# A change to a kernel

A Trainium2 kernel in Tile for eight cores. Each change is traced through the code before it is run; then its result is given, and at the end why.

## The inputs

From the reference program:

~~~python
kernel_name = 'mk_cond_seq_d1_seqx_r2_8a3083'
~~~

The reference program's inputs, by name, type and shape, before any split over the cores:

~~~text
x: bfloat16 [2, 2048, 512]
cond_1024: bfloat16 [2, 512]
L0_cond_g1: bfloat16 [512]
L0_cond_g2: bfloat16 [512]
L0_cond_w_qkv: bfloat16 [512, 1536]
L0_cond_b_qkv: bfloat16 [1536]
L0_cond_w_ao: bfloat16 [512, 512]
L0_cond_b_ao: bfloat16 [512]
L0_cond_w_fc: bfloat16 [512, 4096]
L0_cond_b_fc: bfloat16 [4096]
L0_cond_w_fo: bfloat16 [2048, 512]
L0_cond_b_fo: bfloat16 [512]
L0_cond_w_t1: bfloat16 [512, 1024]
L0_cond_b_t1: bfloat16 [1024]
L0_cond_w_t2: bfloat16 [512, 2048]
L0_cond_b_t2: bfloat16 [2048]
~~~

## The kernel

This version passes the check below.

~~~python
import numpy as np
import concourse.bass as bass
from concourse import mybir
from contextlib import ExitStack
F32 = mybir.dt.float32
F32R = mybir.dt.float32r
BF = mybir.dt.bfloat16
AF = mybir.ActivationFunctionType
ALU = mybir.AluOpType
AX = mybir.AxisListType
P = 128
T = 2048
D = 512
HD = 32
EPS = float(np.finfo(np.float32).eps)
SCALE = 1.0 / float(np.sqrt(HD))
PRE = "L0_cond_"
def input_shard_spec():
    return {"x": ("core_a", None, None), "cond_1024": ("core_a", None)}
def _rope_tables():
    inv = 1.0 / 10000.0 ** (np.arange(0, HD, 2, dtype=np.float32) / np.float32(HD))
    ang = inv[:, None].astype(np.float32) * np.arange(T, dtype=np.float32)[None, :]
    cos = np.repeat(np.cos(ang), 2, axis=0)
    sin = np.repeat(np.sin(ang), 2, axis=0)
    sin[0::2] *= -1.0
    tab = np.stack([np.tile(cos, (4, 1)), np.tile(sin, (4, 1))], axis=1)
    return np.ascontiguousarray(tab, np.float32)
def kernel(tc, ins, outs):
    with ExitStack() as es:
        _body(tc, ins, outs, es)
def _body(tc, ins, outs, es):
    nc = tc.nc
    w = {k[len(PRE):]: v for k, v in ins.items() if k.startswith(PRE)}
    x, cond, out = ins["x"], ins["cond_1024"], outs[0]
    tab_d = nc.inline_tensor(_rope_tables(), name="rope_tab")
    eye = np.eye(P, dtype=np.float32)
    cst_d = nc.inline_tensor(np.ascontiguousarray(np.stack([eye, eye[np.arange(P) ^ 1]], axis=1)), name="cst_tab")
    GROUPS = [list(range(8))]
    ET = mybir.EngineType
    s1p = es.enter_context(tc.tile_pool(name="s1p", bufs=3, space=bass.MemoryType.PSUM))
    fp = es.enter_context(tc.tile_pool(name="fp", bufs=1, space=bass.MemoryType.PSUM))
    s2p = es.enter_context(tc.tile_pool(name="s2p", bufs=3, space=bass.MemoryType.PSUM))
    accp = es.enter_context(tc.tile_pool(name="accp", bufs=1, space=bass.MemoryType.PSUM))
    keep = es.enter_context(tc.tile_pool(name="keep", bufs=1))
    def FB(shape=(P, 512), dt=F32, name="ft"):
        return fp.tile(list(shape), dt, tag="F", name=name)
    def S1B(shape=(P, 512), dt=F32, name="s1"):
        return s1p.tile(list(shape), dt, tag="S1", name=name)
    def S2B(shape=(P, 512), dt=F32, name="s2"):
        return s2p.tile(list(shape), dt, tag="S2", name=name)
    rot = [0]
    def R3(shape=(P, 512), dt=F32, name="r3"):
        rot[0] += 1
        return FB(shape, dt, name) if rot[0] % 4 == 0 else S1B(shape, dt, name)
    def R6(shape=(P, 512), dt=F32, name="r6"):
        rot[0] += 1
        return S2B(shape, dt, name) if rot[0] % 2 == 0 else S1B(shape, dt, name)
    ident = keep.tile([P, P], BF, name="ident")
    oneh = keep.tile([P, 4, P], F32R, name="oneh")
    perm = keep.tile([P, P], F32R, name="perm")
    ones = keep.tile([P, P], F32R, name="ones")
    qT = keep.tile([P, T], F32R, name="qT")
    kT = keep.tile([P, T], F32R, name="kT")
    V = keep.tile([P, 16, 4, 33], BF, name="V")
    wfc = keep.tile([P, 4, 4096], BF, name="wfc")
    wao = keep.tile([P, 4, D], BF, name="wao")
    xown = keep.tile([P, 4, D], BF, name="xown")
    bao = keep.tile([P, D], BF, name="bao")
    vrow = keep.tile([P, P], BF, name="vrow")
    vecs = keep.tile([P, 72], F32, name="vecs")
    ab = keep.tile([P, 16], F32, name="ab")
    bfo = keep.tile([P, D], BF, name="bfo")
    mh = keep.tile([P, 4], F32, name="mh")
    atp = es.enter_context(tc.tile_pool(name="atp", bufs=2))
    wk4 = es.enter_context(tc.tile_pool(name="wk4", bufs=4))
    pro_es = ExitStack()
    pro = pro_es.enter_context(tc.tile_pool(name="pro", bufs=1))
    pro2 = pro_es.enter_context(tc.tile_pool(name="pro2", bufs=2))
    man = tc.manual_schedule(engines={ET.PE, ET.Activation, ET.DVE})
    man.__enter__()
    cst = pro.tile([P, 2, P], F32, name="cst")
    xnat = pro.tile([P, 16, D], BF, name="xnat")
    wt1 = pro.tile([P, 4, 1024], BF, tag="wt1", name="wt1")
    wt2 = [pro.tile([P, 4, 1024], BF, tag="wt2", name="wt2a"), None]
    wraw = pro.tile([P, 4, 3, P], BF, name="wraw")
    brow = pro.tile([P, P], BF, name="brow")
    tab = pro.tile([P, 2, T], F32, name="tab")
    def row(ap):
        return ap.rearrange("(a p) -> a p", p=P)
    def xblk(b):
        nc.sync.dma_start(out=xnat[:, 4 * b:4 * b + 4, :], in_=x[0, b * 512:(b + 1) * 512, :].rearrange("(t p) d -> p t d", p=P))
    nc.vector.memset(vrow[:], 0.0)
    nc.vector.memset(brow[:], 0.0)
    xblk(0)
    nc.scalar.dma_start(out=wt1[:, 0:2, :], in_=w["w_t1"][0:256, :].rearrange("(a p) f -> p a f", p=P))
    nc.sync.dma_start(out=cst[:], in_=cst_d[:, :, :])
    nc.sync.dma_start(out=vrow[0:4, :], in_=row(cond[0, :]))
    nc.scalar.dma_start(out=wt1[:, 2:4, :], in_=w["w_t1"][256:512, :].rearrange("(a p) f -> p a f", p=P))
    xblk(1)
    nc.sync.dma_start(out=vrow[4:12, :], in_=row(w["b_t1"][:]))
    nc.gpsimd.dma_start(out=vrow[12:28, :], in_=row(w["b_t2"][:]))
    nc.gpsimd.dma_start(out=vrow[28:32, :], in_=row(w["g1"][:]))
    nc.gpsimd.dma_start(out=vrow[32:36, :], in_=row(w["g2"][:]))
    nc.gpsimd.dma_start(out=vrow[36:68, :], in_=row(w["b_fc"][:]))
    nc.scalar.dma_start(out=wt2[0][:, 0:2, :], in_=w["w_t2"][0:256, 0:1024].rearrange("(a p) f -> p a f", p=P))
    xblk(2)
    nc.scalar.dma_start(out=wt2[0][:, 2:4, :], in_=w["w_t2"][256:512, 0:1024].rearrange("(a p) f -> p a f", p=P))
    xblk(3)
    pid = nc.sync.partition_id()
    hg = pid % 4
    nc.sync.dma_start(out=brow[0:3, :], in_=w["b_qkv"][:].rearrange("(c x) -> c x", c=3)[:, bass.ds(hg * 128, 128)])
    for c in range(3):
        nc.sync.dma_start(out=wraw[:, :, c, :],
                          in_=w["w_qkv"][:, bass.ds(hg * 128 + c * 512, 128)].rearrange("(a p) f -> p a f", p=P))
    for b in range(4):
        nc.sync.dma_start(out=tab[:, :, b * 512:(b + 1) * 512], in_=tab_d[:, :, b * 512:(b + 1) * 512])
    nc.sync.dma_start(out=xown[:], in_=x[0, :, :].rearrange("(c j p) d -> p c j d", j=4, p=P)[:, :, bass.ds(hg, 1), :].rearrange("p c o d -> p c (o d)"))
    nc.sync.dma_start(out=wao[:], in_=w["w_ao"][:, :].rearrange("(a p) f -> p a f", p=P))
    nc.sync.dma_start(out=bao[:], in_=w["b_ao"][:].rearrange("(o f) -> o f", o=1).partition_broadcast(P))
    nc.sync.dma_start(out=bfo[:], in_=w["b_fo"][:].rearrange("(o f) -> o f", o=1).partition_broadcast(P))
    for a in range(4):
        nc.sync.dma_start(out=wfc[:, a, :], in_=w["w_fc"][a * P:(a + 1) * P, :])
    nc.gpsimd.memset(mh[:], -0.5)
    nc.gpsimd.memset(V[:, :, :, 32:33], 1.0)
    mxs = []
    for i in range(2):
        t = keep.tile([P, 4, P], BF, name=f"mx{i}")
        nc.gpsimd.memset(t[:], 0.0)
        mxs.append(t)
    nc.vector.memset(ones[:].bitcast(F32), 1.0)
    nc.gpsimd.memset(oneh[:].bitcast(F32), 0.0)
    for h in range(4):
        nc.gpsimd.memset(oneh[32 * h:32 * h + 1, h, :].bitcast(F32), 1.0)
    nc.vector.tensor_copy(out=ident[:], in_=cst[:, 0, :])
    nc.vector.tensor_copy(out=perm[:], in_=cst[:, 1, :])
    xT = pro.tile([P, 4, T], F32R, name="xT")
    ssq = pro.tile([P, 16], F32, name="ssq")
    rr = pro.tile([P, 16], F32, name="rr")
    rhi = pro.tile([P, 16], BF, name="rhi")
    rlo = pro.tile([P, 16], F32, name="rlo")
    sqj = pro.tile([P, D], BF, name="sqj")
    def xn_stats(b):
        for t in range(4 * b, 4 * b + 4):
            nc.scalar.activation(sqj[:], xnat[:, t, :], AF.Square, scale=1.0 / float(np.sqrt(D)), accum_out=ssq[:, t:t + 1])
        s = slice(4 * b, 4 * b + 4)
        nc.gpsimd.tensor_scalar_add(out=rr[:, s], in0=ssq[:, s], scalar1=EPS)
        nc.gpsimd.tensor_tensor(out=rr[:, s], in0=rr[:, s], in1=mh[:], op=ALU.pow)
    def xn_diag(b):
        s = slice(4 * b, 4 * b + 4)
        nc.vector.tensor_copy(out=rhi[:, s], in_=rr[:, s])
        nc.vector.tensor_tensor(out=rlo[:, s], in0=rr[:, s], in1=rhi[:, s], op=ALU.subtract)
        dg = pro2.tile([P, 4, 2, P], BF, name="dg")
        for t in range(4):
            nc.vector.tensor_scalar_mul(out=dg[:, t, 0, :], in0=ident[:], scalar1=rr[:, 4 * b + t:4 * b + t + 1])
            nc.vector.tensor_scalar_mul(out=dg[:, t, 1, :], in0=ident[:], scalar1=rlo[:, 4 * b + t:4 * b + t + 1])
        return dg
    def xn_mm(b, dg, split):
        for a in range(4):
            pt = R6()
            for t in range(4):
                for i in range(2):
                    nc.tensor.matmul(pt[:, t * P:(t + 1) * P], lhsT=xnat[:, 4 * b + t, a * P:(a + 1) * P], rhs=dg[:, t, i, :],
                                     start=(t == 0 and i == 0), stop=(i == 1), skip_group_check=True)
            dst = xT[:, a, b * 512:(b + 1) * 512]
            if split and a % 2 == 0:
                nc.scalar.activation(dst, pt[:], AF.Copy)
            else:
                nc.vector.tensor_copy(out=dst, in_=pt[:])
    xn_stats(0)
    xn_stats(1)
    dg0 = xn_diag(0)
    vt = FB((P, P), BF, "vt")
    nc.tensor.transpose(vt[:], vrow[:], ident[:])
    nc.vector.tensor_copy(out=vecs[:], in_=vt[:, 0:72])
    condT = pro.tile([P, 4], BF, name="condT")
    nc.vector.tensor_copy(out=condT[:], in_=vecs[:, 0:4])
    xn_mm(0, dg0, 0)
    dg1 = xn_diag(1)
    xn_stats(2)
    t1 = FB((P, 8), F32, "t1")
    for o in range(8):
        for a in range(4):
            nc.tensor.matmul(t1[:, o:o + 1], lhsT=wt1[:, a, o * P:(o + 1) * P], rhs=condT[:, a:a + 1],
                             start=(o == 0 and a == 0), stop=(a == 3), skip_group_check=True)
    u = pro.tile([P, 8], F32, name="u")
    nc.vector.tensor_tensor(out=u[:], in0=t1[:], in1=vecs[:, 4:12], op=ALU.add)
    eg = pro.tile([P, 4], F32, name="eg")
    nc.scalar.activation(eg[:], u[:, 4:8], AF.Exp, scale=-1.0)
    nc.vector.tensor_scalar_add(out=eg[:], in0=eg[:], scalar1=1.0)
    sg = pro.tile([P, 4], F32, name="sg")
    nc.vector.reciprocal(out=sg[:], in_=eg[:])
    hid = pro.tile([P, 4], F32, name="hid")
    nc.vector.tensor_tensor(out=hid[:], in0=u[:, 0:4], in1=u[:, 4:8], op=ALU.mult)
    nc.vector.tensor_tensor(out=hid[:], in0=hid[:], in1=sg[:], op=ALU.mult)
    hl = pro.tile([P, 4, 2], BF, name="hl")
    nc.vector.tensor_copy(out=hl[:, :, 0], in_=hid[:])
    nc.vector.tensor_tensor(out=hl[:, :, 1], in0=hid[:], in1=hl[:, :, 0], op=ALU.subtract)
    xn_mm(1, dg1, 1)
    xn_stats(3)
    dg2 = xn_diag(2)
    tp = pro.tile([P, 16], F32, name="tp")
    def t2_mm(half, t2, os_):
        for o in os_:
            for a in range(4):
                nc.tensor.matmul(t2[:, o, :], lhsT=wt2[half][:, a, o * P:(o + 1) * P], rhs=hl[:, a, :],
                                 start=(o == 0 and a == 0), stop=(a == 3), skip_group_check=True)
    def t2_fin(half, t2):
        t2s = pro.tile([P, 8, 2], F32, name=f"t2s{half}")
        nc.vector.tensor_copy(out=t2s[:], in_=t2[:])
        hsl = slice(8 * half, 8 * half + 8)
        nc.vector.tensor_tensor(out=tp[:, hsl], in0=t2s[:, :, 0], in1=t2s[:, :, 1], op=ALU.add)
        nc.vector.tensor_tensor(out=tp[:, hsl], in0=tp[:, hsl], in1=vecs[:, 12 + 8 * half:20 + 8 * half], op=ALU.add)
        b0 = 8 * half
        nc.vector.scalar_tensor_tensor(out=ab[:, b0:b0 + 4], in0=tp[:, b0 + 4:b0 + 8], scalar=1.0,
                                       in1=vecs[:, 28 + 4 * half:32 + 4 * half], op0=ALU.add, op1=ALU.mult)
        nc.vector.tensor_copy(out=ab[:, b0 + 4:b0 + 8], in_=tp[:, b0:b0 + 4])
    t2 = FB((P, 8, 2), F32, "t2")
    t2_mm(0, t2, range(8))
    t2_fin(0, t2)
    wt2[1] = pro.tile([P, 4, 1024], BF, tag="wt2", name="wt2b")
    nc.sync.dma_start(out=wt2[1][:], in_=w["w_t2"][:, 1024:2048].rearrange("(a p) f -> p a f", p=P))
    xn_mm(2, dg2, 1)
    dg3 = xn_diag(3)
    wsc = pro.tile([P, 4, 3, P], F32R, name="wsc")
    for a in range(4):
        if a % 2 == 0:
            nc.scalar.activation(wsc[:, a, :, :], wraw[:, a, :, :], AF.Copy, scale=ab[:, a:a + 1])
        else:
            nc.vector.tensor_scalar_mul(out=wsc[:, a, :, :], in0=wraw[:, a, :, :], scalar1=ab[:, a:a + 1])
    sh2 = pro.tile([P, 4, 2], F32R, name="sh2")
    nc.vector.tensor_copy(out=sh2[:], in_=ab[:, 4:8].unsqueeze(2).to_broadcast([P, 4, 2]))
    w0 = pro.tile([P, 4, 3, P], F32R, name="w0")
    nc.vector.tensor_copy(out=w0[:], in_=wraw[:])
    bt = FB((P, P), BF, "bt")
    nc.tensor.transpose(bt[:], brow[:], ident[:])
    cqk = pro.tile([P, 3], F32, name="cqk")
    nc.vector.tensor_copy(out=cqk[:], in_=bt[:, 0:3])
    xn_mm(3, dg3, 1)
    cps = FB((P, 3, 2), F32, "cps")
    for c in range(3):
        for a in range(4):
            nc.tensor.matmul(cps[:, c, :], lhsT=w0[:, a, c, :], rhs=sh2[:, a, :], start=(c == 0 and a == 0), stop=(a == 3),
                             skip_group_check=True)
    nc.vector.tensor_tensor(out=cqk[:], in0=cps[:, :, 0], in1=cqk[:], op=ALU.add)
    kqt = []
    def raw_half(ci, b, p, half):
        for a in (2 * half, 2 * half + 1):
            nc.tensor.matmul(p[:], lhsT=wsc[:, a, ci, :], rhs=xT[:, a, b * 512:(b + 1) * 512], start=(a == 0), stop=(a == 3))
    def raw(ci, b, p=None):
        if p is None:
            p = R3(name="raw")
            raw_half(ci, b, p, 0)
        raw_half(ci, b, p, 1)
        if ci == 0 and b:
            if not kqt:
                kqt.append(pro.tile([P, 3, 512], F32R, tag="wt1", name="kqt"))
            ks = kqt[0][:, b - 1, :]
        else:
            ks = pro2.tile([P, 512], F32R, name="ks")
        nc.scalar.activation(ks[:], p[:], AF.Identity, bias=cqk[:, ci:ci + 1])
        return ks
    def rope(ci, b, ks, fast, late=False):
        p = FB(name="rotp") if late else R3(name="rotp")
        nc.tensor.matmul(p[:], lhsT=perm[:], rhs=ks[:], start=True, stop=True)
        bs = slice(b * 512, (b + 1) * 512)
        dst = (qT, kT)[ci][:, bs]
        ta = pro2.tile([P, 512], F32, name="ta")
        tb = pro2.tile([P, 512], F32, name="tb")
        eng = nc.vector if fast else nc.gpsimd
        eng.tensor_tensor(out=ta[:], in0=ks[:].bitcast(F32), in1=tab[:, 0, bs], op=ALU.mult)
        nc.vector.tensor_tensor(out=tb[:], in0=p[:], in1=tab[:, 1, bs], op=ALU.mult)
        eng.tensor_tensor(out=dst, in0=ta[:], in1=tb[:], op=ALU.add)
    def vraw(b):
        p = R3(name="raw")
        for a in range(4):
            nc.tensor.matmul(p[:], lhsT=wsc[:, a, 2, :], rhs=xT[:, a, b * 512:(b + 1) * 512], start=(a == 0), stop=(a == 3))
        vs = pro2.tile([P, 512], BF, name="vs")
        nc.scalar.activation(vs[:], p[:], AF.Identity, bias=cqk[:, 2:3])
        return vs
    def vtr(b, vs):
        p = R3((P, 4, P), BF, name="vtp")
        for t in range(4):
            nc.tensor.transpose(p[:, t, :], vs[:, t * P:(t + 1) * P], ident[:])
        nc.scalar.activation(V[:, 4 * b:4 * b + 4, :, 0:32], p[:].rearrange("p t (h d) -> p t h d", h=4), AF.Copy)
    units = [(c, hp) for c in range(4) for hp in range(2)]
    NU = len(units)
    NS = 16 * NU
    mts = {}
    pms = {}
    def s1_mm(n, hi, ap):
        u, r = divmod(n, 16)
        c, hp = units[u]
        j, kc = divmod(r, 4)
        h = 2 * hp + hi
        col = c * 512 + j * P
        nc.tensor.matmul(ap, lhsT=qT[32 * h:32 * h + 32, col:col + P],
                         rhs=kT[32 * h:32 * h + 32, kc * 512:(kc + 1) * 512], start=True, stop=True, tile_position=(32 * h, 0))
    def s1_red(n, hi, t):
        u, r = divmod(n, 16)
        j, kc = divmod(r, 4)
        if u not in pms:
            pms[u] = wk4.tile([P, 4, 4, 2], F32, name="pm")
        pm = pms[u]
        if hi is None:
            nc.vector.tensor_reduce(out=pm[:, j, kc, :], in_=t[:], axis=AX.X, op=ALU.max)
        else:
            nc.vector.tensor_reduce(out=pm[:, j, kc, hi:hi + 1], in_=t[:], axis=AX.X, op=ALU.max)
    def mx_make(u):
        hp = units[u][1]
        mxv = mxs[hp][:, :, :].rearrange("p j (h d) -> p j h d", d=32)[:, :, 2 * hp:2 * hp + 2, 0]
        nc.vector.tensor_reduce(out=mxv, in_=pms[u][:].rearrange("p j k h -> p j h k"), axis=AX.X, op=ALU.max)
    def mt_make(u):
        hp = units[u][1]
        mt = atp.tile([P, 512], F32R, name="mt")
        tpm = S1B((P, 4, P), BF, "tpm")
        for j in range(4):
            nc.tensor.transpose(tpm[:, j, :], mxs[hp][:, j, :], ident[:])
        nc.vector.tensor_scalar_mul(out=mt[:], in0=tpm[:].rearrange("p a b -> p (a b)"), scalar1=-1.0)
        mts[u] = mt
    def s1_pre(j, kc):
        n = 4 * j + kc
        ts = [R6(), R6()]
        for hi in range(2):
            s1_mm(n, hi, ts[hi][:])
        for hi in range(2):
            s1_red(n, hi, ts[hi])
    kq = raw(0, 0)
    k0 = raw(1, 0)
    rope(0, 0, kq, True)
    k1 = raw(1, 1)
    rope(1, 0, k0, True)
    k2 = raw(1, 2)
    rope(1, 1, k1, False)
    s1_pre(0, 0)
    s1_pre(1, 0)
    k3 = raw(1, 3)
    rope(1, 2, k2, False)
    s1_pre(2, 0)
    s1_pre(3, 0)
    rope(1, 3, k3, False)
    vs = None
    for kc in range(1, 4):
        for j in range(4):
            s1_pre(j, kc)
            if j == 0:
                vs = vraw(kc - 1)
            if j == 2:
                vtr(kc - 1, vs)
    mx_make(0)
    kqs = {1: raw(0, 1), 2: raw(0, 2)}
    mt_make(0)
    vs = vraw(3)
    kqs[3] = raw(0, 3)
    vtr(3, vs)
    now = [0]
    later = []
    pools = {}
    def ffn_steps(c, recv):
        wk = pools["wk"]
        wfo = pools["wfo"]
        def FT(shape=(P, 512), dt=F32, name="ft"):
            if now[0] < NS + 2:
                return FB(shape, dt, name)
            rot[0] += 1
            i = rot[0] % 7
            if i == 6:
                return FB(shape, dt, name)
            return S1B(shape, dt, name) if i % 2 else S2B(shape, dt, name)
        xb = wk.tile([P, D], F32, name="xb")
        nc.gpsimd.tensor_tensor(out=xb[:], in0=xown[:, c, :], in1=bao[:], op=ALU.add)
        loc = wk.tile([P, 4, P], BF, name="loc")
        nc.gpsimd.tensor_copy(out=loc[:], in_=recv[:, bass.ds(goff, 4), :])
        yield now[0] + 7
        pt = FT((P, 4, P), BF, "ptr")
        for a in range(4):
            nc.tensor.transpose(pt[:, a, :], loc[:, a, :], ident[:])
        at = wk.tile([P, 4, P], BF, name="at")
        nc.scalar.activation(at[:], pt[:], AF.Copy)
        yield now[0] + 2
        pp = FT((P, D), F32, "pp")
        for a in range(4):
            heavy[0] = 1
            nc.tensor.matmul(pp[:], lhsT=at[:, a, :], rhs=wao[:, a, :], start=(a == 0), stop=(a == 3))
            if a == 1:
                yield now[0] + 1
        x2 = wk.tile([P, D], F32, name="x2")
        nc.vector.tensor_tensor(out=x2[:], in0=pp[:], in1=xb[:], op=ALU.add)
        junk = wk.tile([P, D], BF, name="junk")
        ss = wk.tile([P, 1], F32, name="ss")
        nc.scalar.activation(junk[:], x2[:], AF.Square, scale=1.0 / float(np.sqrt(D)), accum_out=ss[:])
        rs = wk.tile([P, 1], F32, name="rs")
        nc.gpsimd.tensor_scalar_add(out=ss[:], in0=ss[:], scalar1=EPS)
        nc.gpsimd.tensor_tensor(out=rs[:], in0=ss[:], in1=mh[:, 0:1], op=ALU.pow)
        z = wk.tile([P, D], BF, name="z")
        nc.gpsimd.tensor_scalar_mul(out=z[:], in0=x2[:], scalar1=rs[:])
        x2b = wk.tile([P, D], F32, name="x2b")
        nc.gpsimd.tensor_tensor(out=x2b[:], in0=x2[:], in1=bfo[:], op=ALU.add)
        yield now[0] + 3
        pz = FT((P, 4, P), BF, "pz")
        for a in range(4):
            nc.tensor.transpose(pz[:, a, :], z[:, a * P:(a + 1) * P], ident[:])
        hT = wk.tile([P, 4, P], BF, name="hT")
        for a in range(4):
            nc.scalar.activation(hT[:, a, :], pz[:, a, :], AF.Identity, scale=ab[:, 8 + a:9 + a], bias=ab[:, 12 + a:13 + a])
        yield now[0] + 2
        yT = wk.tile([P, 16, P], BF, name="yT")
        for f in range(8):
            pf = FT((P, 4, P), F32, "pf")
            for gate in range(2):
                heavy[0] = 1
                for i in range(2):
                    col = (1 - gate) * 2048 + (2 * f + i) * P
                    nc.tensor.matmul(pf[:, 2 * gate + i, :], lhsT=vrow[:], rhs=ident[:, 36 + col // P:37 + col // P].to_broadcast([P, P]),
                                     start=(i == 0 and gate == 0), stop=False, skip_group_check=True)
                    for a in range(4):
                        nc.tensor.matmul(pf[:, 2 * gate + i, :], lhsT=wfc[:, a, col:col + P], rhs=hT[:, a, :],
                                         start=False, stop=(a == 3), skip_group_check=True)
                if gate == 0:
                    yield now[0] + 1
            th = wk.tile([P, 2, P], F32, name="th")
            vv = wk.tile([P, 2, P], F32, name="vv")
            yo_ = yT[:, 2 * f:2 * f + 2, :]
            if now[0] >= NS + 2:
                nc.scalar.activation(th[:], pf[:, 0:2, :], AF.Tanh, scale=0.5)
                nc.vector.scalar_tensor_tensor(out=vv[:], in0=th[:], scalar=1.0, in1=pf[:, 0:2, :], op0=ALU.add, op1=ALU.mult)
                nc.vector.scalar_tensor_tensor(out=yo_, in0=vv[:], scalar=0.5, in1=pf[:, 2:4, :], op0=ALU.mult, op1=ALU.mult)
            else:
                gu = wk.tile([P, 4, P], F32, name="gu")
                nc.scalar.activation(gu[:], pf[:], AF.Copy)
                def finish_y(th=th, vv=vv, gu=gu, yo_=yo_):
                    nc.scalar.activation(th[:], gu[:, 0:2, :], AF.Tanh, scale=0.5)
                    nc.gpsimd.tensor_tensor(out=vv[:], in0=gu[:, 0:2, :], in1=gu[:, 2:4, :], op=ALU.mult)
                    nc.gpsimd.tensor_scalar(out=th[:], in0=th[:], scalar1=0.5, scalar2=0.5, op0=ALU.mult, op1=ALU.add)
                    nc.gpsimd.tensor_tensor(out=yo_, in0=vv[:], in1=th[:], op=ALU.mult)
                later.append(finish_y)
            yield now[0] + (1 if f < 7 else 3)
        po = FT((P, D), F32, "po")
        for n in range(16):
            heavy[0] = 1
            nc.tensor.matmul(po[:], lhsT=yT[:, n, :], rhs=wfo[:, n, :], start=(n == 0), stop=(n == 15))
            if n % 3 == 2:
                yield now[0] + 1
        yo = wk.tile([P, D], BF, name="yo")
        nc.vector.tensor_tensor(out=yo[:], in0=po[:], in1=x2b[:], op=ALU.add)
        allo = pools["late"].tile([P, 8, D], BF, name="allo")
        with tc.collective(replica_groups=GROUPS, shared_outs=[allo[:]], sems=1) as cc:
            inc = cc.remote_dma_broadcast_einops(allo[:], yo[:], remote_sem=cc.sems[0], repeat="R p f -> S p R f")
            cc.wait_inc(cc.sems[0], inc, acquire=[allo[:]])
        for b in range(2):
            nc.sync.dma_start(out=out[b, c * 512:(c + 1) * 512, :].rearrange("(j p) d -> p j d", p=P), in_=allo[:, 4 * b:4 * b + 4, :])
    def late_pro():
        t2 = FB((P, 8, 2), F32, "t2")
        for q in range(4):
            t2_mm(1, t2, range(2 * q, 2 * q + 2))
            yield now[0] + 1
        t2_fin(1, t2)
        for b in range(1, 4):
            rope(0, b, kqs[b], False, True)
            yield now[0] + 2
    bg = [[late_pro(), 2]]
    heavy = [0]
    def bg_step():
        heavy[0] = 0
        for e in list(bg):
            if e[1] > now[0]:
                continue
            try:
                e[1] = next(e[0])
            except StopIteration:
                bg.remove(e)
                if "wk" not in pools:
                    pro_es.close()
                    wk = es.enter_context(tc.tile_pool(name="wk", bufs=2, reuse_waits="tile"))
                    late = es.enter_context(tc.tile_pool(name="late", bufs=1, reuse_waits="tile"))
                    wfo = late.tile([P, 16, D], BF, name="wfo")
                    for a in range(4):
                        nc.sync.dma_start(out=wfo[:, 4 * a:4 * a + 4, :],
                                          in_=w["w_fo"][a * 512:(a + 1) * 512, :].rearrange("(c p) f -> p c f", p=P))
                    pools.update(wk=wk, late=late, wfo=wfo)
            return
    gp_pid = nc.gpsimd.partition_id()
    goff = (gp_pid // 4) * 4
    pes = {}
    accs = {}
    sends = {}
    def pv(g):
        u, kt = divmod(g, 16)
        c, hp = units[u]
        if kt == 0:
            accs[u] = accp.tile([P, 8, 33], F32, name="acc")
        acc = accs[u]
        pe = pes.pop(g)
        for hi in range(2):
            for j in range(4):
                nc.tensor.matmul(acc[:, hi * 4 + j, :], lhsT=pe[:, hi, j * P:(j + 1) * P], rhs=V[:, kt, 2 * hp + hi, :],
                                 start=(kt == 0 and hi == 0 and j == 0), stop=(kt == 15), skip_group_check=True)
        if kt < 15:
            return
        if hp == 0:
            sends[c] = atp.tile([P, 8, P], BF, name="send")
        send = sends[c]
        rc = atp.tile([P, 8, 1], F32, name="rc")
        nc.vector.reciprocal(out=rc[:], in_=acc[:, :, 32:33])
        for hi in range(2):
            h = 2 * hp + hi
            nc.vector.tensor_tensor(out=send[:, 0:4, 32 * h:32 * h + 32], in0=acc[:, 4 * hi:4 * hi + 4, 0:32],
                                    in1=rc[:, 4 * hi:4 * hi + 4, :].to_broadcast([P, 4, 32]), op=ALU.mult)
        if hp == 1:
            nc.gpsimd.tensor_copy(out=send[:, 4:8, :], in_=send[:, 0:4, :])
            recv = atp.tile([P, 8, P], BF, name="recv")
            with tc.collective(replica_groups=GROUPS, shared_outs=[recv[:]], sems=1) as cc:
                inc = cc.remote_dma_broadcast_einops(recv[:], send[:], remote_sem=cc.sems[0], rearrange="R P S F -> S P R F")
                cc.wait_inc(cc.sems[0], inc, acquire=[recv[:]])
            bg.append([ffn_steps(c, recv), now[0]])
    sched = {g: [] for g in range(NS)}
    for uu in range(NU):
        if uu + 1 < NU:
            todo = list(range(16 * (uu + 1) + (0 if uu < 2 else 3), 16 * (uu + 2)))
            for i, n in enumerate(todo):
                sched[16 * uu + i * 13 // len(todo)].append(n)
        if uu + 3 < NU:
            for i in range(3):
                sched[16 * uu + 13 + i].append(16 * (uu + 3) + i)
    for g in range(NS):
        now[0] = g
        u, kt = divmod(g, 16)
        c, hp = units[u]
        mt = mts[u]
        ns = sched[g]
        S1T = S1B
        s2 = [S2B(), S2B()]
        pad = heavy[0] == 0 or g < 32 or NS - 16 <= g < NS - 13
        hs = [2 * hp, 2 * hp + 1]
        reds = []
        def s1_go(n, hi):
            t = S1T()
            s1_mm(n, hi, t[:])
            reds.append((n, hi, t))
        for hi, h in enumerate(hs):
            if pad:
                nc.tensor.matmul(s2[hi][:], lhsT=oneh[:, h, :], rhs=mt[:], start=True, stop=False)
            else:
                nc.tensor.matmul(s2[hi][:], lhsT=ones[32 * h:32 * h + 1, :], rhs=mt[32 * h:32 * h + 1, :], start=True, stop=False,
                                 tile_position=(32 * h, 0))
        if ns and not pad:
            s1_go(ns[0], 0)
        for hi, h in enumerate(hs):
            nc.tensor.matmul(s2[hi][:], lhsT=kT[32 * h:32 * h + 32, kt * P:(kt + 1) * P],
                             rhs=qT[32 * h:32 * h + 32, c * 512:(c + 1) * 512], start=False, stop=True, tile_position=(32 * h, 0))
        if ns and pad:
            s1_go(ns[0], 0)
        if ns:
            s1_go(ns[0], 1)
        for n in ns[1:]:
            s1_go(n, 0)
            s1_go(n, 1)
        pe = wk4.tile([P, 2, 512], BF, name="pe")
        for hi in range(2):
            nc.scalar.activation(pe[:, hi, :], s2[hi][:], AF.Exp, scale=SCALE)
        pes[g] = pe
        for fn in later:
            fn()
        later.clear()
        for r in reds:
            s1_red(*r)
        if kt == 12 and u + 1 < NU:
            mx_make(u + 1)
        if g >= 2:
            pv(g - 2)
        if kt == 13 and u + 1 < NU:
            mt_make(u + 1)
        bg_step()
    for g in (NS - 2, NS - 1):
        now[0] = g + 2
        for fn in later:
            fn()
        later.clear()
        pv(g)
        bg_step()
    while bg:
        now[0] += 1
        bg_step()
    man.__exit__(None, None, None)
~~~

## The check

Each version is built for the chip and then run in the instruction-level simulator with its race detector on. The run must end, and the outputs must be finite and agree with the reference within bounds. A version can fail by a data race, a semaphore race, a deadlock, NaN or inf, wrong values, a read of memory that it has not written, or a refusal by the build. The simulator fills memory that was never written with NaN and refuses most reads of bytes that still belong to an earlier tile. Tile gives a tile its slot at its first write; tiles of one tag take their slots in the order in which the code first writes them, while other ready work may be reordered; a deadlock over slots is found when the kernel is built.

## Change 1, to the kernel above

~~~diff
--- before.py
+++ after.py
@@ -406,27 +406,31 @@
         yT = wk.tile([P, 16, P], BF, name="yT")
         for f in range(8):
             pf = FT((P, 4, P), F32, "pf")
+            tail = now[0] >= NS + 2
             for gate in range(2):
                 heavy[0] = 1
                 for i in range(2):
                     col = (1 - gate) * 2048 + (2 * f + i) * P
-                    nc.tensor.matmul(pf[:, 2 * gate + i, :], lhsT=vrow[:], rhs=ident[:, 36 + col // P:37 + col // P].to_broadcast([P, P]),
-                                     start=(i == 0 and gate == 0), stop=False, skip_group_check=True)
+                    if tail:
+                        nc.tensor.matmul(pf[:, 2 * gate + i, :], lhsT=vrow[:], rhs=ident[:, 36 + col // P:37 + col // P].to_broadcast([P, P]),
+                                         start=(i == 0 and gate == 0), stop=False, skip_group_check=True)
                     for a in range(4):
                         nc.tensor.matmul(pf[:, 2 * gate + i, :], lhsT=wfc[:, a, col:col + P], rhs=hT[:, a, :],
-                                         start=False, stop=(a == 3), skip_group_check=True)
+                                         start=(not tail and i == 0 and gate == 0 and a == 0), stop=(a == 3), skip_group_check=True)
                 if gate == 0:
                     yield now[0] + 1
             th = wk.tile([P, 2, P], F32, name="th")
             vv = wk.tile([P, 2, P], F32, name="vv")
             yo_ = yT[:, 2 * f:2 * f + 2, :]
-            if now[0] >= NS + 2:
+            if tail:
                 nc.scalar.activation(th[:], pf[:, 0:2, :], AF.Tanh, scale=0.5)
                 nc.vector.scalar_tensor_tensor(out=vv[:], in0=th[:], scalar=1.0, in1=pf[:, 0:2, :], op0=ALU.add, op1=ALU.mult)
                 nc.vector.scalar_tensor_tensor(out=yo_, in0=vv[:], scalar=0.5, in1=pf[:, 2:4, :], op0=ALU.mult, op1=ALU.mult)
             else:
                 gu = wk.tile([P, 4, P], F32, name="gu")
-                nc.scalar.activation(gu[:], pf[:], AF.Copy)
+                for i in range(4):
+                    col = 36 + 2 * f + (16 if i < 2 else 0) + i % 2
+                    nc.scalar.activation(gu[:, i, :], pf[:, i, :], AF.Identity, bias=vecs[:, col:col + 1])
                 def finish_y(th=th, vv=vv, gu=gu, yo_=yo_):
                     nc.scalar.activation(th[:], gu[:, 0:2, :], AF.Tanh, scale=0.5)
                     nc.gpsimd.tensor_tensor(out=vv[:], in0=gu[:, 0:2, :], in1=gu[:, 2:4, :], op=ALU.mult)
@@ -438,7 +442,7 @@
         for n in range(16):
             heavy[0] = 1
             nc.tensor.matmul(po[:], lhsT=yT[:, n, :], rhs=wfo[:, n, :], start=(n == 0), stop=(n == 15))
-            if n % 3 == 2:
+            if n % 2 == 1 and n < 15:
                 yield now[0] + 1
         yo = wk.tile([P, D], BF, name="yo")
         nc.vector.tensor_tensor(out=yo[:], in0=po[:], in1=x2b[:], op=ALU.add)
@@ -521,39 +525,48 @@
         if uu + 3 < NU:
             for i in range(3):
                 sched[16 * uu + 13 + i].append(16 * (uu + 3) + i)
+    s2t = {}
+    def shift(g, hi, pad):
+        u = g // 16
+        hp = units[u][1]
+        h = 2 * hp + hi
+        t = s2t[g, hi] = S2B()
+        if pad:
+            nc.tensor.matmul(t[:], lhsT=oneh[:, h, :], rhs=mts[u][:], start=True, stop=False)
+        else:
+            nc.tensor.matmul(t[:], lhsT=ones[32 * h:32 * h + 1, :], rhs=mts[u][32 * h:32 * h + 1, :], start=True, stop=False,
+                             tile_position=(32 * h, 0))
+    def smm(g, hi):
+        u, kt = divmod(g, 16)
+        c, hp = units[u]
+        h = 2 * hp + hi
+        nc.tensor.matmul(s2t[g, hi][:], lhsT=kT[32 * h:32 * h + 32, kt * P:(kt + 1) * P],
+                         rhs=qT[32 * h:32 * h + 32, c * 512:(c + 1) * 512], start=False, stop=True, tile_position=(32 * h, 0))
+    shift(0, 0, True)
     for g in range(NS):
         now[0] = g
         u, kt = divmod(g, 16)
         c, hp = units[u]
-        mt = mts[u]
         ns = sched[g]
-        S1T = S1B
-        s2 = [S2B(), S2B()]
         pad = heavy[0] == 0 or g < 32 or NS - 16 <= g < NS - 13
-        hs = [2 * hp, 2 * hp + 1]
         reds = []
         def s1_go(n, hi):
-            t = S1T()
+            t = S1B()
             s1_mm(n, hi, t[:])
             reds.append((n, hi, t))
-        for hi, h in enumerate(hs):
-            if pad:
-                nc.tensor.matmul(s2[hi][:], lhsT=oneh[:, h, :], rhs=mt[:], start=True, stop=False)
-            else:
-                nc.tensor.matmul(s2[hi][:], lhsT=ones[32 * h:32 * h + 1, :], rhs=mt[32 * h:32 * h + 1, :], start=True, stop=False,
-                                 tile_position=(32 * h, 0))
-        if ns and not pad:
+        smm(g, 0)
+        shift(g, 1, False)
+        if ns:
             s1_go(ns[0], 0)
-        for hi, h in enumerate(hs):
-            nc.tensor.matmul(s2[hi][:], lhsT=kT[32 * h:32 * h + 32, kt * P:(kt + 1) * P],
-                             rhs=qT[32 * h:32 * h + 32, c * 512:(c + 1) * 512], start=False, stop=True, tile_position=(32 * h, 0))
-        if ns and pad:
-            s1_go(ns[0], 0)
+        smm(g, 1)
         if ns:
             s1_go(ns[0], 1)
         for n in ns[1:]:
             s1_go(n, 0)
             s1_go(n, 1)
+        if not pad and g + 1 < NS:
+            shift(g + 1, 0, False)
+        s2 = [s2t.pop((g, 0)), s2t.pop((g, 1))]
         pe = wk4.tile([P, 2, 512], BF, name="pe")
         for hi in range(2):
             nc.scalar.activation(pe[:, hi, :], s2[hi][:], AF.Exp, scale=SCALE)
@@ -570,6 +583,8 @@
         if kt == 13 and u + 1 < NU:
             mt_make(u + 1)
         bg_step()
+        if pad and g + 1 < NS:
+            shift(g + 1, 0, True)
     for g in (NS - 2, NS - 1):
         now[0] = g + 2
         for fn in later:
@@ -577,7 +592,10 @@
         later.clear()
         pv(g)
         bg_step()
-    while bg:
+    while bg or later:
         now[0] += 1
+        for fn in later:
+            fn()
+        later.clear()
         bg_step()
     man.__exit__(None, None, None)
~~~

### Trace

1. The hunks, in the diff's order.
 - `ffn_steps`: `tail` is fixed per `f`. With `tail` false the four `vrow` bias matmuls go, `start` moves to the first `wfc` matmul, and the bias comes from `vecs` through four `AF.Identity` activations into `gu`. Touched: the F bank, `gu`, `vecs`.
 - `po` loop: yields change from `n % 3 == 2` to odd `n` below 15. This moves the times at which the one F slot is taken.
 - Main loop: new `s2t`, `shift`, `smm`. The S2 tag (3 slots) is now written one tile ahead, and head 1 is always seeded by a one-row matmul.
 - `shift(g + 1, 0, True)` comes after `bg_step()` when `pad`.
 - Final loop: `while bg or later`, draining `later`.

2. Bias columns. The removed matmul adds `vrow[36 + col // P, m]` on partition m, with `col // P = (1-gate)*16 + 2f + i`. `vrow[36:68]` holds `b_fc`, and `vecs` is the transposed copy `vt[:, 0:72]`. The new index is `36 + 2 * f + (16 if i < 2 else 0) + i % 2`.
 - f=0: slots 0 to 3 use 52, 53, 36, 37. The old path uses 36+16, 36+17, 36, 37.
 - f=7: 66, 67, 50, 51, inside 72 columns.
 - `vecs` is in `keep`, F32, written in the prologue, and is a `[P,1]` bias as `cqk` is elsewhere. ScalarE may read PSUM and takes per-partition biases (the Trainium skill, ScalarE page). Closed.

3. Does dropping the bias matmuls leave an accumulation without its clear? `pf` is 4*128 fp32 = 2048 bytes, one bank. The first matmul (gate 0, i 0, a 0) has `start` true. The Trainium skill's PSUM page says this clears the whole bank's bits on the written quadrants. Slot 0 is then overwritten; a=1..3 add. Slot 1's a=0 finds clear bits and overwrites; so do slots 2 and 3. No further `start` comes in the bank while `pf` lives, because F has one slot. For `tail`, the first bias matmul keeps `start` and the `wfc` matmul has it false. Closed by the `start=(not tail and ...)` expression.

4. Can `tail` disagree with `FT`'s choice or strand a `finish_y`? `FT` tests `now[0] < NS + 2` at the same moment, so F goes with `tail` false. If the gate yield crosses 130, the stored value keeps the bias consistent across the yield. A `finish_y` appended then runs at the next `now`, since the final loop drains `later` before `bg_step()`. The yield before `po` is `now[0] + 3` at f=7, so `yT` is complete first.

5. Does the longer `po` make two generators want the single F slot out of order? A generator that is waiting while a later one holds F, then runs first, would put PE in a cycle. By hand:
 - c=0 is appended at 32+1 = 33 (`pv` of g=31). First step 33, due 40. ptr 40, pp 42 and 43, pz 46, f0 48, f7 62 and 63, due 66. New `po`: n pairs at 66, 67, ..., 73, end 73.
 - c=1 is appended at 65; c=0 is due 66, so c=1 does its first step (no F tile) at 65, due 72. At 72 and 73 c=0 is earlier in `bg` and wins. c=1 ptr at 74.
 - c=1: f0 82, f7 96 and 97, `po` 100 to 107. c=2, appended at 97, does its first step at 98, due 105, and waits; ptr 108.
 - c=2: f0 116, f6 128 and 129, f7 130 and 131, `po` 134 to 141. c=3, appended at 129, does its first step at 132, due 139, ptr 142.
 So each later generator only does its F-free first step inside a gap of an earlier one. While F is held across a yield, the yield is `now + 1` and the holder is first in the list. Closed by those times.

6. The crossing case in c=2: f6 starts at 128, `tail` false, in F; its activations run at 129 and `finish_y` at 130, drained by the loop. f7 starts at 130, `tail` true, on the rotating tags. `gu`, `th`, `vv` have two slots and their readers are emitted one step later, before the next `gu` two steps on. Closed.

7. S2 slots. Order of first writes: (0,0), (0,1), (1,0), (1,1), (2,0)...
 - g=0: `shift(0,0,True)` slot 0, `shift(0,1,False)` slot 1, at the end `shift(1,0,True)` slot 2.
 - g=1: (1,1) needs the slot of (0,0), released by the `Exp` of g=0, emitted earlier.
 - Middle, not `pad`: (g+1,0) is written before g's `Exp` is emitted; it needs the tile three back, (g-1,1), whose `Exp` belongs to g-1.
 - g=127: `g + 1 < NS` stops the look-ahead; both tiles are popped and read. The tail's `S2B` comes after.
 Does an `Exp` wait on later PE work? It reads `s2t[g, hi]` after `smm(g, hi)`, earlier on PE. No cycle.

8. S1 slots: with two entries in `ns`, four S1 tiles precede the reductions, against three slots. The fourth waits for the first tile's DVE reduction, which needs only the first matmul; the DVE work ahead of it belongs to the prior iteration. The look-ahead `shift` sits behind that fourth matmul on PE but nothing on DVE ahead of that reduction reads it. No cycle.

9. Who writes `mts[u]` before the early read? `shift(16(u+1), 0)` is reached at kt=15 of u; `mt_make(u + 1)` runs at kt=13. `shift(0, 0, True)` follows `mt_make(0)`. `mt` has two slots: unit 2's copy is made in unit 1 at kt=13, after unit 0's last `shift` at kt=15 of unit 0. Closed.

10. Is a one-row seed right for head 1 when `pad` is true? `oneh[:, h, :]` is one only in row 32h, so it selects `mt[32h]`; `ones[32h:32h+1]` times `mt[32h:32h+1]` gives the same product. Operand partitions 32h agree with `tile_position=(32 * h, 0)`.

11. Two TensorE writes in one bank: with `pad`, the 128-row `shift(g+1,0,True)` is now directly followed by the 32-row `smm(g+1,0)` in the same bank. The Trainium skill's PSUM page forbids different row tiles of one tiling mode at once. Here the seed occupies every row group, the small tile's included, so the two are not disjoint row tiles that run side by side, and the TensorE page says matmuls start and end in program order. The one-row path uses the same row group as its `smm`. For a full tile followed by a smaller one the Trainium skill does not name a collision; a small doubt stays. Accumulation is right: `start` clears, `smm` adds on all 512 columns.

12. Collectives: `recv` and `allo` keep one order for every core, at 33, 65, 73, 97, 107, 129, 141, 175; all eight cores trace the same Python. `allo`'s single slot is reused only some 34 steps later, through `shared_outs` as before.

13. Weighing. No fault was found. The riskiest new access is the look-ahead seed `shift(g + 1, 0, False)` in the third S2 slot, ahead of g's `Exp`; it is closed by the release of (g-1,1) at the earlier `Exp`. Next is F under the longer `po`, closed by the list order in `bg_step`. The forecast is that the version passes.

Verdict before the run: it passes the check (chance of passing: 91 in 100).

### Result

The version passed the check.

## Why change 1 passed

A near version read memory that it had not written, or went out of bounds:

~~~text
concourse.bass_interp.WorkerFailure: Worker process crashed during simulation: 1 (exit code 1), 2 (exit code 1), 3 (exit code 1), 4 (exit code 1), 5 (exit code 1), 6 (exit code 1), 8 (exit code 1)
Worker 1 raised RuntimeError: Attempt to read data for sbuf tensor yT_4253 (id: 313) accessed memory that's potentially conflicting with
- yT_2103 (line 406, id: 155)
(The other workers' errors are in this exception's `raised`, and on stderr.)
~~~

From that version to this one:

~~~diff
--- before.py
+++ after.py
@@ -593,6 +593,9 @@
         pv(g)
         bg_step()
-    while bg:
+    while bg or later:
         now[0] += 1
+        for fn in later:
+            fn()
+        later.clear()
         bg_step()
     man.__exit__(None, None, None)
~~~

The weakest place is the last `finish_y` of block c=2. With `if n % 2 == 1 and n < 15:`, `po` takes eight steps, so c=0 ends at 73, c=1 at 107 and c=2 starts f=0 at 116. Its f=6 then begins at 128 with `tail` false and reaches `later.append(finish_y)` at 129, in the last `bg_step()` before the final loop. The `while bg or later` loop drains it at 130. `po` first reads `yT` at 134.

The near version has `while bg:` and no drain, so that closure is never emitted. Slices 12 and 13 of c=2's `yT` stay unwritten, and `po` reads them at n=12 and n=13. `yT` has two slots, so those bytes are likely still c=0's tile. That fits `yT_4253` conflicting with `yT_2103`, though the message does not name the blocks.

The kernel before the change has no drain in its final loop either, and passes. Its `n % 3 == 2` gives six steps, c=2 starts f=0 at 112, its last closure is appended at 127, and the step at 128 drains it. The rule, that a queued closure must be emitted before its output is read, comes from the code; the message shows the refusal.

The trace in hindsight. The forecast was right. Step 6 decided it: f=6 starts at 128, its closure is queued at 129 and the new loop drains it at 130, after step 4 had asked whether a `finish_y` could be stranded. Step 13 ranked the look-ahead seed as riskiest, while the near version's run shows the drain carrying the case. The schedule in step 5 recounts: 73, 107, 141, with c=3's first transpose at 142. The pass supports the slot orders of steps 7 and 8 in the simulator. The doubt in step 11 about a full-array seed followed by a 32-row matmul in one bank stays open on the chip: not run.

To carry over. When a change adds yields to a generator whose deferred closures are drained only by certain loops, recount the steps to find the last closure queued, and check that a later loop emits it before its output is read.
